# A change to a kernel

A Trainium2 kernel in raw Bass. Each change is traced through the code before it is run; then its result is given, and at the end why.

## The inputs

From the reference program:

~~~python
kernel_name = 'mk_perceiver_d2_seqx_r4_f1c90a'
~~~

The reference program's inputs, by name, type and shape:

~~~text
x: float32 [8, 64, 512]
ctx_1024: float32 [8, 1601, 256]
mask_BxS2_bf1: bool [8, 1601]
L0_xattn_Wq: float32 [512, 512]
L0_xattn_bq: float32 [512]
L0_xattn_Wk: float32 [256, 512]
L0_xattn_bk: float32 [512]
L0_xattn_Wv: float32 [256, 512]
L0_xattn_bv: float32 [512]
L0_xattn_Wkv_dca: float32 [256, 1024]
L0_xattn_bkv_dca: float32 [1024]
L0_xattn_qn_w: float32 [32]
L0_xattn_qn_b: float32 [32]
L0_xattn_kn_w: float32 [32]
L0_xattn_kn_b: float32 [32]
L0_xattn_kn_dca_w: float32 [32]
L0_xattn_kn_dca_b: float32 [32]
L0_xattn_Wo: float32 [512, 512]
L0_xattn_bo: float32 [512]
L0_attn_W_Q: float32 [16, 128, 512]
L0_attn_W_K: float32 [16, 128, 512]
L0_attn_W_V: float32 [16, 128, 512]
L0_attn_W_O: float32 [16, 512, 128]
L0_ffn_gate_w: float32 [8, 512]
L0_ffn_w_up: float32 [1408, 512]
L0_ffn_w_gate: float32 [1408, 512]
L0_ffn_w_down: float32 [512, 1408]
L0_ffn_up_A: float32 [8, 16, 512]
L0_ffn_up_B: float32 [8, 1408, 16]
L0_ffn_gate_A: float32 [8, 16, 512]
L0_ffn_gate_B: float32 [8, 1408, 16]
L0_ffn_down_A: float32 [8, 16, 1408]
L0_ffn_down_B: float32 [8, 512, 16]
L1_xattn_Wq: float32 [512, 2048]
L1_xattn_Wk: float32 [256, 1024]
L1_xattn_Wv: float32 [256, 1024]
L1_xattn_Wo: float32 [2048, 512]
L1_attn_w_qkv: float32 [2560, 512]
L1_attn_w_o: float32 [512, 2048]
L1_ffn_w_up: float32 [1024, 512]
L1_ffn_w_down: float32 [512, 1024]
~~~

## The kernel

This version passes the check below. Parts that the changes do not touch are left out, as marked.

~~~python
from contextlib import ExitStack
import numpy as np
import concourse.bass as bass
import concourse.mybir as mybir
F32 = mybir.dt.float32
F32R = mybir.dt.float32r
BF16 = mybir.dt.bfloat16
U8 = mybir.dt.uint8
U32 = mybir.dt.uint32
ALU = mybir.AluOpType
ACT = mybir.ActivationFunctionType
AX = mybir.AxisListType
P = 128
B, S, D = 8, 64, 512
# ... lines 15 to 51 left out
class Schedule:
    def __init__(self, steps):
        self.steps, self.part, self.place, self.counts = steps, None, {}, {}
    def begin(self, part):
        self.part = part
# ... lines 57 to 60 left out
    def find(self, part, step, name):
        bank, n = self.place[part, name]
        if part != "prologue":
            n = n + self.counts.get(("prologue", bank), 0) + self.counts.get(("body", bank), 0) * step
# ... lines 65 to 510 left out
def x0_main_attention(nc, c, d, ps, qT, wkv, bk, kn, ctxT, y, load_context, y_loaded, load_output):
    with Stage(nc, "x0b") as st:
# ... lines 513 to 582 left out
        apart = st.sem("apart")
# ... lines 584 to 595 left out
        with nc.Block() as block:
# ... lines 597 to 603 left out
            def _(pe):
                def make(seq, e):
# ... lines 606 to 609 left out
                    if kind == "Y":
# ... lines 611 to 614 left out
                        pe.sem_inc(apart, 1)
# ... lines 616 to 627 left out
                    if kind == "W":
# ... lines 629 to 645 left out
                    if kind == "V":
# ... lines 647 to 675 left out
                def step(part, seq, n):
# ... lines 677 to 734 left out
                    if t is not None:
# ... lines 736 to 742 left out
                        if kt == FULL:
                            pe.sem_inc(apart, 1)
# ... lines 745 to 752 left out
            def _(g_):
                def deviations(seq, half, j):
# ... lines 755 to 757 left out
                    g_.sem_inc(apart, 1)
# ... lines 759 to 764 left out
                def step(part, seq, n):
                    t = lagged(part, n, LAG_SUB)
                    if t is not None and t % KT and not (part == "last" and t >= LATE):
# ... lines 768 to 776 left out
                        g_.sem_inc(apart, 1)
# ... lines 778 to 903 left out
            def _(act):
                def take(seq, e):
# ... lines 906 to 923 left out
                    if e[0] == "W":
# ... lines 925 to 932 left out
                    if e[0] == "V":
# ... lines 934 to 1004 left out
def self_attention_0(nc, c, d):
    with Stage(nc, "a0") as st:
# ... lines 1007 to 1033 left out
        def window(h, text):
            return [(h + {"W": 1, "N": -1, "F": -1, "V": -1, "O": -2}.get(w[0], 0), w[0], int(w[1:] or 0))
                    for w in text.split()]
        FULL_WINDOW = "W0 P0 N W1 P1 O W2 P2 G F S V"
        STEPS = HA // 2 - 2
        def plan(part):
            if part == "prologue":
                return ([(0, "W", k) for k in range(3)] + window(0, "W0 P0 W1 P1 W2 P2 G S")
                        + window(1, "W0 P0 N W1 P1 W2 P2 G F S V"))
            if part == "body":
                return window(0, FULL_WINDOW) + window(1, FULL_WINDOW)
            return window(0, FULL_WINDOW) + window(1, "P0 N P1 O P2 G F S V") + window(2, "N O F V") + window(3, "O")
        sched = Schedule(STEPS)
        for part in ("prologue", "body", "last"):
# ... lines 1048 to 1064 left out
        def steps(eng, body):
            body("prologue", 0, 0)
# ... lines 1067 to 1069 left out
        with nc.Block() as block:
# ... lines 1071 to 1093 left out
            def _(pe):
# ... lines 1095 to 1103 left out
                def body(part, i, first):
                    for off, op, k in plan(part):
                        u, h = off % 2, first + off
                        nth = (i if part != "prologue" else -1) + (1 + off // 2)
                        if op in "WGPSFV":
                            out, done = wait_free(pe, part, i, (off, op, k))
                        if op == "W" and k == 0:
                            pe.wait_ge(wn_loaded[u], 48 * nth + 48)
                        if op == "G":
                            pe.wait_ge(won_loaded[u], 16 * nth + 16)
                        if op in "WG":
                            for j in range(DC):
                                src = wn[u][k][:, j * P:(j + 1) * P] if op == "W" else won[u][:, j, :]
# ... lines 1117 to 1144 left out
                        if op == "V":
# ... lines 1146 to 1151 left out
                        if op == "O":
# ... lines 1153 to 1162 left out
            def _(act):
# ... lines 1164 to 1168 left out
                def body(part, i, first):
                    for off, op, k in plan(part):
# ... lines 1171 to 1177 left out
                        if op == "W" and k == 2:
                            act.activation(wvT[u][:, :], src, ACT.Copy).then_inc(done, 1)
                        elif op == "W":
                            act.activation(wT[u][k][0][:, :], src, ACT.Copy).then_inc(wT_hi, 1)
                        if op == "G":
# ... lines 1183 to 1191 left out
                        if op == "V":
# ... lines 1193 to 1195 left out
            def _(v):
# ... lines 1197 to 1205 left out
                def body(part, i, first):
                    for off, op, k in plan(part):
                        u, h = off % 2, first + off
                        if op in "WGV":
                            if op == "W" and k == 2:
# ... lines 1211 to 1214 left out
                            hi_done, lo_done, n, (hi, lo) = {
                                "W": (wT_hi, wT_done, 2 * h + (k + 1), wT[u][k % 2]), "G": (wo_hi, wo_done, h + 1, woT[u]),
                                "V": (z_hi, z_done, h + 1, zT[u])}[op]
# ... lines 1218 to 1224 left out
                        if op == "N":
# ... lines 1226 to 1378 left out
def ffn_hidden(nc, c, d, ps, cb, mk, a0, ad, bdT):
    with Stage(nc, "fh") as st:
# ... lines 1381 to 1409 left out
        apart = st.sem("apart")
# ... lines 1411 to 1413 left out
        U, G, LOW = ps[:, 2, :], ps[:, 3, :], (ps[:, 4, :], ps[:, 5, :])
        def window(off, text):
            return [(off + {"W": 1, "w": 1, "L": 1, "l": 1, "A": -1}.get(w[0], 0), w[0], int(w[1:] or 0))
                    for w in text.split()]
        TILE = "U0 G0 W0 W1 w0 w1 U1 G1 A0 A1 L l D d"
        STEPS = (HT - 3) // 2
        assert HT == 2 * STEPS + 3
        def plan(part):
            if part == "prologue":
                return window(0, "W0 w0 W1 w1 L l") + window(1, "U0 G0 W0 W1 w0 w1 U1 G1 L l D d")
            if part == "body":
                return window(0, TILE) + window(1, TILE)
            return window(0, TILE) + window(1, "U0 G0 U1 G1 D d A0 A1") + window(2, "A0 A1")
        sched = Schedule(STEPS)
        for part in ("prologue", "body", "last"):
# ... lines 1429 to 1445 left out
        def steps(eng, body):
            body("prologue", 0, -1)
# ... lines 1448 to 1450 left out
        def nth_of_parity(part, i, off):
            return (i if part != "prologue" else -1) + (off + 1) // 2
        with nc.Block() as block:
            @block.sync
            def _(sp):
# ... lines 1456 to 1466 left out
                def reload(u, m):
                    sp.wait_ge(w_done, 3 * m - 3)
                    sp.sem_inc(apart, 1)
                    load(u, m)
                    sp.wait_ge(wd_done, m - 1)
                    sp.sem_inc(apart, 1)
# ... lines 1473 to 1481 left out
            def _(pe):
# ... lines 1483 to 1486 left out
                def body(part, i, first):
                    for off, op, k in plan(part):
                        u, h = (off + 1) % 2, first + off
                        nth = nth_of_parity(part, i, off)
                        if op in "WLD":
                            out, done = wait_free(pe, part, i, (off, op, k))
                            if op == "W" and k == 0:
# ... lines 1494 to 1496 left out
                            pe.sem_inc(apart, 1)
                            srcs = {"W": [wn[u][k][:, j * P:(j + 1) * P] for j in range(DC)],
# ... lines 1499 to 1503 left out
                        if op in "UG":
                            m = "UG".index(op)
                            bank, ready, read = ((U, u_ready, silu_done), (G, g_ready, prod_done))[m]
# ... lines 1507 to 1561 left out
            def _(g_):
                def body(part, i, first):
                    for off, op, k in plan(part):
                        u, h = (off + 1) % 2, first + off
                        if op == "G" and k == 1:
                            hi, lo = (a[:, bass.ds(h, 1), :].rearrange("p a n -> p (a n)") for a in mixed)
                            g_.wait_ge(both_done, h + 1)
                            g_.sem_inc(apart, 1)
                            g_.tensor_copy(hi, both[u][:, :]).then_inc(mixed_hi, 1)
                            g_.wait_ge(mixed_hi, h + 1)
                            g_.sem_inc(apart, 1)
# ... lines 1573 to 1575 left out
            def _(v):
# ... lines 1577 to 1585 left out
                def body(part, i, first):
                    for off, op, k in plan(part):
# ... lines 1588 to 1602 left out
                        if op == "G":
                            v.wait_ge(silu_done, 2 * h + k + 3)
                            v.wait_ge(g_ready, 2 * h + k + 1)
                            v.tensor_tensor(prod[k], silu[k], G, ALU.mult).then_inc(prod_done, 1)
                            v.wait_ge(prod_done, 2 * h + k + 3)
                            v.tensor_tensor(ch[u][k], prod[k], cb[k][:, :], ALU.mult).then_inc(ch_done, 1)
                            if k == 1:
                                v.wait_ge(ch_done, 2 * h + 2)
                                if part != "prologue":
                                    v.wait_ge(mixed_done, h)
                                    v.sem_inc(apart, 1)
# ... lines 1614 to 1659 left out
        part = lambda i: slice(i * H1 * HD1 // 4, (i + 1) * H1 * HD1 // 4)
# ... lines 1661 to 1732 left out
def x1_attention(nc, c, d, ps, qz, wkT, y, mask8, load_context, y_loaded, mask_loaded):
    with Stage(nc, "x1b") as st:
# ... lines 1735 to 1743 left out
        py = st.sb("py", [P, CC, COLS])
# ... lines 1745 to 1755 left out
        HERE = {1: ("Y", 2, 0), 3: ("Y", 2, 1), 5: ("Y", 3, 0), 6: ("Y", 3, 1), 7: ("Q", 1, 0), 8: ("Q", 1, 1)}
        AHEAD = {14: ("Q", 0, 0), 16: ("Q", 0, 1), 19: ("Y", 0, 0), 20: ("Y", 0, 1), 21: ("Y", 1, 0), 22: ("Y", 1, 1)}
# ... lines 1758 to 1765 left out
        def piece_parts(kind, i, ch):
            if kind == "Q":
# ... lines 1768 to 1770 left out
        def piece_width(kind, i):
            return COLS if kind == "Q" or QUADS1[i][1] > 1 else TAIL1
# ... lines 1773 to 1785 left out
        apart = st.sem("apart")
# ... lines 1787 to 1795 left out
        with nc.Block() as block:
# ... lines 1797 to 1905 left out
            def _(g_):
                def step(part, seq, par, n):
                    t = lagged(part, n, LAG_SUB)
                    if t is not None and t % KT:
# ... lines 1910 to 1918 left out
                        g_.sem_inc(apart, 1)
# ... lines 1920 to 2068 left out
def x1_output(nc, c, d, ps, zT):
    with Stage(nc, "x1c") as st:
        G = 2
        split_pair = lambda name, shape: [st.sb(f"{name}{i}", shape, F32R) for i in ("hi", "lo")]
        wo = [st.sb(f"wo{i}", [P, G, D]) for i in range(H1 // G)]
        w2 = [split_pair(f"w{u}", [P, G, D]) for u in range(2)]
        z2 = [split_pair(f"z{u}", [P, G, B * S]) for u in range(2)]
        loaded, projected = [st.sem(f"loaded{i}") for i in range(H1 // G)], st.sem("projected")
        w_hi, z_hi, w_done, z_done = st.sem("w_hi"), st.sem("z_hi"), st.sem("w_done"), st.sem("z_done")
        used = st.sem("used")
        with nc.Block() as block:
            @block.sync
            def _(sp):
                for i in range(H1 // G):
                    sp.dma_start(wo[i][:, :, :], d["L1_xattn_Wo"][i * G * P:(i + 1) * G * P, :]
                                 .rearrange("(h p) n -> p h n", p=P)).then_inc(loaded[i], 16)
            @block.tensor
            def _(pe):
                for i in range(H1 // G):
                    pe.wait_ge(w_done, i + 1)
                    pe.wait_ge(z_done, i + 1)
                    for t in range(T):
                        for j in range(G):
                            h = G * i + j
                            mm = matmul3(pe, ps[:, t, :], [a[:, j, t * P:(t + 1) * P] for a in z2[i % 2]],
                                         [a[:, j, :] for a in w2[i % 2]], start=(h == 0), stop=(h == H1 - 1))
                        if i == H1 // G - 1:
                            mm.then_inc(projected, 1)
                    if i < H1 // G - 1:
                        mm.then_inc(used, 1)
            @block.scalar
            def _(act):
                for i in range(H1 // G):
                    if i >= 2:
                        act.wait_ge(used, i - 1)
                    act.activation(z2[i % 2][0][:, :, :], zT[:, G * i:G * i + G, :], ACT.Copy).then_inc(z_hi, 1)
                    act.wait_ge(loaded[i], 16)
                    act.activation(w2[i % 2][0][:, :, :], wo[i][:, :, :], ACT.Copy).then_inc(w_hi, 1)
            @block.vector
            def _(v):
                for i in range(H1 // G):
                    v.wait_ge(z_hi, i + 1)
                    split(v, z2[i % 2][0][:, :, :], z2[i % 2][1][:, :, :], zT[:, G * i:G * i + G, :]).then_inc(z_done, 1)
                    v.wait_ge(w_hi, i + 1)
                    split(v, w2[i % 2][0][:, :, :], w2[i % 2][1][:, :, :], wo[i][:, :, :]).then_inc(w_done, 1)
                for t in range(T):
                    v.wait_ge(projected, t + 1)
                    v.tensor_tensor(c.X[:, t, :], c.X[:, t, :], ps[:, t, :], ALU.add)
HR, KVR, HDR = 32, 4, 64
PAIRSR = HR // KVR // 2
def self_attention_1(nc, c, d, load_after, gpsimd_after, scalar_after):
    with Stage(nc, "a1") as st:
        ps = st.psum()
        split_pair = lambda name, shape: [st.sb(f"{name}{i}", shape, F32R) for i in ("hi", "lo")]
        wn = [st.sb(f"wn{u}", [P, D]) for u in range(2)]
        won = [st.sb(f"won{u}", [P, DC, P]) for u in range(2)]
        wkvn = [st.sb(f"wkvn{k}", [HDR, D]) for k in range(2)]
        wT = [split_pair(f"wT{u}", [P, DC * P]) for u in range(2)]
        woT = [split_pair(f"woT{u}", [P, D]) for u in range(2)]
        wkT = split_pair("wkT", [P, DC, 2, HDR])
        wvT = st.sb("wvT", [P, DC, HDR])
        xT = split_pair("xT", [P, DC, B * S])
        zT = [split_pair(f"zT{u}", [P, B * S]) for u in range(2)]
        zeros = st.sb("zeros", [P, P], F32R)
        plain = [st.sb(f"plain{i}", [P, B * S]) for i in range(3)]
        straight = st.sb("straight", [P, B * S])
        crossed = st.sb("crossed", [P, B * S])
        cosine, sine = st.sb("cosine", [P, B * S]), st.sb("sine", [P, B * S])
        turn = st.sb("turn", [P, P])
        qT = [st.sb(f"qT{i}", [P, B * S]) for i in range(2)]
        kT = st.sb("kT", [P, B * S])
        vn = st.sb("vn", [P, T * HDR])
        pT = [st.sb(f"pT{u}", [P, T * P]) for u in range(2)]
        causal = st.sb("causal", [P, P])
        ln = NormTranspose(st, c, ps)
        sm = SmallSoftmax(st, HDR ** -0.5, causal[:, :].unsqueeze(1).broadcast_to([P, T, P]))
        wn_loaded = [st.sem(f"wn_loaded{u}") for u in range(2)]
        won_loaded = [st.sem(f"won_loaded{u}") for u in range(2)]
        kv_loaded, tables_loaded, zeroed = st.sem("kv_loaded"), st.sem("tables_loaded"), st.sem("zeroed")
        x_hi, x_done = st.sem("x_hi"), st.sem("x_done")
        wT_hi, wT_done = st.sem("wT_hi"), st.sem("wT_done")
        wo_hi, wo_done = st.sem("wo_hi"), st.sem("wo_done")
        kv_hi, kv_done = st.sem("kv_hi"), st.sem("kv_done")
        z_hi, z_done = st.sem("z_hi"), st.sem("z_done")
        v_done = st.sem("v_done")
        plain_done = st.sem("plain_done")
        straight_done = st.sem("straight_done")
        rotated = st.sem("rotated")
        apart = st.sem("apart")
        projected = st.sem("projected")
        full = [st.sem(f"full{i}") for i in range(4)]
        free = [st.sem(f"free{i}") for i in range(4)]
# ... lines 2161 to 2177 stand in the diff
        fills = lambda off, op, k: [] if op in "NO" else [(off, op, 0), (off, op, 1)] if op == "S" else [(off, op, k)]
        sched = Schedule(STEPS)
        for part in ("prologue", "body", "last"):
            sched.begin(part)
            fill = 0
            for entry in plan(part):
                for name in fills(*entry):
                    sched.add(name, fill % 4)
                    fill += 1
                if part == "body" and entry[1:] in (("B", 0), ("C", 0), ("A", 1)):
                    fill += 1
        def wait_free(pe, part, i, name):
            bank, n = sched.find(part, i, name)
            pe.wait_ge(free[bank], n + 1)
            return ps[:, bank, :], full[bank]
        def wait_full(eng, part, i, name):
            bank, n = sched.find(part, i, name)
            eng.wait_ge(full[bank], n + 1)
            return ps[:, bank, :], free[bank]
        def wait_copied(eng, part, i, name):
            bank, n = sched.find(part, i, name)
            eng.wait_ge(free[bank], n + 2)
        def head_no(part, i, off):
            return (i if part != "prologue" else -1) + (off + 2) // PAIRSR
        def rotation_no(part, i, off, k):
            return (1 + PAIRSR) * head_no(part, i, off) + (0 if k else 1 + (off + 2) % PAIRSR)
        def steps(eng, body):
            body("prologue", 0, -2)
            with eng.Fori(0, STEPS) as i:
                body("body", i, PAIRSR * i + 2)
            body("last", STEPS, PAIRS - 2)
        with nc.Block() as block:
            @block.sync
            def _(sp):
                w = d["L1_attn_w_qkv"]
                def load_query(u, m):
                    sp.dma_start(wn[u][:, :], w[bass.ds(m * P, P), :]).then_inc(wn_loaded[u], 16)
                def load_out(u, m):
                    sp.dma_start(won[u][:, :, :], d["L1_attn_w_o"][:, bass.ds(m * P, P)]
                                 .rearrange("(t p) n -> p t n", p=P)).then_inc(won_loaded[u], 16)
                def load_kv(g):
                    for k in range(2):
                        sp.dma_start(wkvn[k][:, :], w[bass.ds(g * HDR + (HR + KVR * k) * HDR, HDR), :]
                                     ).then_inc(kv_loaded, 16)
                def reload(u, m):
                    sp.wait_ge(wT_done, m - 1)
                    sp.sem_inc(apart, 1)
                    load_query(u, m)
                    sp.wait_ge(wo_done, m - 1)
                    sp.sem_inc(apart, 1)
                    load_out(u, m)
                load_kv(0)
                load_query(0, 0)
                for dst, src in ((turn, c.tables["turn"]), (cosine, c.tables["cosine"]), (sine, c.tables["sine"]),
                                 (causal, c.tables["causal"])):
                    sp.dma_start(dst[:, :], src).then_inc(tables_loaded, 16)
                load_query(1, 1)
                load_out(0, 0)
                load_out(1, 1)
                with sp.Fori(0, KVR - 1) as g:
                    sp.wait_ge(kv_done, 2 * g + 2)
                    sp.sem_inc(apart, 1)
                    load_kv(g + 1)
                    for j in range(PAIRSR):
                        reload(j % 2, PAIRSR * g + (j + 2))
                for j in range(2):
                    reload(j, PAIRS - 2 + j)
                load_after(sp)
            @block.gpsimd
            def _(g_):
                ln.gpsimd(g_)
                g_.wait_ge(tables_loaded, 64)
                def body(part, i, first):
                    for off, op, k in plan(part):
                        if op != "R":
                            continue
                        n = rotation_no(part, i, off, k)
                        src = plain[2 if k else off % 2]
                        g_.wait_ge(plain_done, n + 1)
                        g_.wait_ge(rotated, n + 1)
                        g_.sem_inc(apart, 1)
# ... lines 2259 to 2262 left out
            def _(pe):
# ... lines 2264 to 2273 left out
                def body(part, i, first):
                    for off, op, k in plan(part):
                        u, m, g = off % 2, first + off, head_no(part, i, off)
                        nth = (PAIRSR // 2 * i if part != "prologue" else -2) + (1 + off // 2)
# ... lines 2278 to 2280 left out
                        if op == "W":
                            pe.wait_ge(wn_loaded[u], 16 * nth + 16)
                            pe.sem_inc(apart, 1)
# ... lines 2284 to 2286 left out
                        if op == "G":
                            pe.wait_ge(won_loaded[u], 16 * nth + 16)
                            pe.sem_inc(apart, 1)
# ... lines 2290 to 2292 left out
                        if op == "A":
                            if k == 0:
                                pe.wait_ge(kv_loaded, 32 * g + 32)
                            pe.sem_inc(apart, 1)
# ... lines 2297 to 2306 left out
                                w = [a[:, :].rearrange("p (j e) -> p j e", j=DC) for a in wT[u]]
                            for j in range(DC):
                                mm = matmul3(pe, out, [a[:, j, :] for a in w], [a[:, j, :] for a in xT],
                                             start=(j == 0), stop=(j == DC - 1))
                            mm.then_inc(done, 1)
                        if op == "C":
                            pe.wait_ge(kv_done, 2 * g + 2)
                            pe.sem_inc(apart, 1)
                            for t in range(T):
                                for j in range(DC):
                                    mm = pe.matmul(out[:, t * HDR:(t + 1) * HDR], c.xT[:, j, t * P:(t + 1) * P],
                                                   wvT[:, j, :], start=(j == 0), stop=(j == DC - 1))
                            mm.then_inc(done, 1)
                        if op == "R":
                            pe.wait_ge(plain_done, rotation_no(part, i, off, k) + 1)
                            pe.matmul(out, turn[:, :], plain[2 if k else u][:, :], start=True, stop=True).then_inc(done, 1)
                        if op == "S":
                            pe.wait_ge(rotated, rotation_no(part, i, off, 0) + 2)
                            for _out, early in outs:
                                pe.sem_inc(early, 1)
                            for t in range(T):
                                for half in range(2):
                                    rows = slice(HDR * half, HDR * half + HDR)
                                    mm = pe.matmul(outs[half][0][:, t * P:(t + 1) * P], qT[u][rows, t * P:(t + 1) * P],
                                                   kT[rows, t * P:(t + 1) * P], start=True, stop=True)
                                    if t == T - 1:
                                        mm.then_inc(sm.scores_ready, 1)
                        if op == "F":
                            pe.wait_ge(sm.probs_ready, 2 * m + k + 1)
                            pe.sem_inc(apart, 1)
                            for t in range(T):
                                mm = pe.transpose(out[:, t * P:(t + 1) * P], sm.probs[k][:, t, :], c.ident[:, :])
                            mm.then_inc(done, 1)
                        if op == "V":
                            for half in range(2):
                                wait_copied(pe, part, i, (off, "F", half))
                            pe.wait_ge(v_done, g + 1)
                            pe.sem_inc(apart, 1)
                            for t in range(T):
                                for half in range(2):
                                    mm = pe.matmul(out[HDR * half:HDR * half + HDR, t * P:(t + 1) * P],
                                                   vn[:, t * HDR:(t + 1) * HDR], pT[half][:, t * P:(t + 1) * P],
                                                   start=True, stop=True)
                            mm.then_inc(done, 1)
                        if op == "O":
                            pe.wait_ge(z_done, m + 1)
                            pe.wait_ge(wo_done, m + 1)
                            final = part == "last" and off == 1
                            for t in range(T):
                                mm = matmul3(pe, ps[:, 4 + t, :], [a[:, t * P:(t + 1) * P] for a in zT[u]],
                                             [a[:, :] for a in woT[u]], start=False, stop=final, skip_group_check=True)
                                if final:
                                    mm.then_inc(projected, 1)
                steps(pe, body)
            @block.scalar
            def _(act):
                ln.scalar(act)
                for t in range(T):
                    act.wait_ge(ln.xT_done, t + 1)
                    act.activation(xT[0][:, :, t * P:(t + 1) * P], c.xT[:, :, t * P:(t + 1) * P], ACT.Copy
                                   ).then_inc(x_hi, 1)
                def body(part, i, first):
                    for off, op, k in plan(part):
                        u, m, g = off % 2, first + off, head_no(part, i, off)
                        if op in "NOR":
                            continue
                        if op == "S":
                            for half in range(2):
                                sm.scalar_exp(act, half, 2 * m + half)
                            continue
                        src, done = wait_full(act, part, i, (off, op, k))
                        if op == "W":
                            act.activation(wT[u][0][:, :], src, ACT.Copy).then_inc(wT_hi, 1)
                        if op == "G":
                            act.activation(woT[u][0][:, :], src, ACT.Copy).then_inc(wo_hi, 1)
                        if op == "A":
                            both = src[:, 0:DC * HDR].rearrange("p (j n) -> p j n", n=HDR)
                            if k == 0:
                                for half in range(2):
                                    act.activation(wkT[0][:, :, half, :], both, ACT.Copy).then_inc(kv_hi, 1)
# ... lines 2387 to 2392 stand in the diff
                        if op == "C":
                            act.activation(vn[:, :], src[:, 0:T * HDR], ACT.Copy).then_inc(done, 1)
                            wait_copied(act, part, i, (off, op, k))
                            act.sem_inc(v_done, 1)
                        if op == "F":
                            act.sem_inc(sm.probs_flipped, 1)
                            act.activation(pT[k][:, :], src, ACT.Copy).then_inc(done, 1)
                        if op == "V":
                            act.activation(zT[u][0][:, :], src, ACT.Copy).then_inc(z_hi, 1)
                steps(act, body)
                scalar_after(act)
            @block.vector
            def _(v):
                for sem in (*free, rotated):
                    v.sem_inc(sem, 1)
                v.memset(zeros[:, :].bitcast(F32), 0.0).then_inc(zeroed, 1)
                ln.vector(v)
                for t in range(T):
                    v.wait_ge(x_hi, t + 1)
                    rows = slice(t * P, (t + 1) * P)
                    split(v, xT[0][:, :, rows], xT[1][:, :, rows], c.xT[:, :, rows]).then_inc(x_done, 1)
                v.wait_ge(tables_loaded, 64)
                def body(part, i, first):
                    for off, op, k in plan(part):
                        u, m, g = off % 2, first + off, head_no(part, i, off)
                        if op in "WGV":
                            src, done = wait_full(v, part, i, (off, op, k))
                            hi_done, lo_done, (hi, lo) = {"W": (wT_hi, wT_done, wT[u]), "G": (wo_hi, wo_done, woT[u]),
                                                          "V": (z_hi, z_done, zT[u])}[op]
                            v.wait_ge(hi_done, m + 1)
                            split(v, hi[:, :], lo[:, :], src).then_inc(done, 1)
                            wait_copied(v, part, i, (off, op, k))
                            v.sem_inc(lo_done, 1)
                        if op == "A":
                            if k == 0:
                                src, done = wait_full(v, part, i, (off, op, k))
                                v.wait_ge(kv_hi, 2 * g + 2)
                                both = src[:, 0:DC * HDR].rearrange("p (j n) -> p j n", n=HDR)
                                split(v, wkT[0][:, :, 0, :], wkT[1][:, :, 0, :], both)
                                split(v, wkT[0][:, :, 1, :], wkT[1][:, :, 1, :], both).then_inc(done, 1)
                            wait_copied(v, part, i, (off, op, k))
                            v.sem_inc(kv_done, 1)
                        if op == "R":
                            n = rotation_no(part, i, off, k)
                            src, done = wait_full(v, part, i, (off, op, k))
                            v.wait_ge(rotated, n + 1)
                            v.tensor_tensor(crossed[:, :], src, sine[:, :], ALU.mult).then_inc(done, 1)
                            wait_copied(v, part, i, (off, op, k))
                            v.wait_ge(straight_done, n + 1)
                            v.tensor_tensor((kT if k else qT[u])[:, :], straight[:, :], crossed[:, :], ALU.add
                                            ).then_inc(rotated, 1)
                        if op == "S":
                            for half in range(2):
                                src, done = wait_full(v, part, i, (off, op, half))
                                sm.vector_before_exp(v, src, half, 2 * m + half, released=done)
                        if op == "N":
                            for half in range(2):
                                sm.vector_after_exp(v, half, 2 * m + half)
                steps(v, body)
                for t in range(T):
                    v.wait_ge(projected, t + 1)
                    v.tensor_tensor(c.X[:, t, :], c.X[:, t, :], ps[:, 4 + t, :], ALU.add)
HI = 1024
LEVELS = 127.0
ROUND = 1.5 * 2.0 ** 23
FLOOR = 1e-5
def self_attention_1_and_ffn(nc, c, d):
    with Stage(nc, "fw") as st:
        wn = [st.sb(f"wn{k}", [P, 4096]) for k in range(2)]
        hada = st.sb("hada", [P, P])
        signed = [st.sb(f"signed{i}", [P, 4, P], F32R) for i in range(8)]
        wsum = st.sb("wsum", [P, 2])
        scrap = st.sb("scrap", [P, 4096], BF16)
        loaded, hada_loaded = [st.sem(f"loaded{k}") for k in range(2)], st.sem("hada_loaded")
        signs_done, sums_done = st.sem("signs_done"), st.sem("sums_done")
        def load(sp):
            sp.dma_start(hada[:, :], c.tables["hadamard"]).then_inc(hada_loaded, 16)
            sp.dma_start(wn[0][:, :].rearrange("p (t n) -> p t n", n=D), d["L1_ffn_w_up"].rearrange("(t p) n -> p t n", p=P)
                         ).then_inc(loaded[0], 16)
            sp.dma_start(wn[1][:, :].rearrange("p (t n) -> p t n", n=HI), d["L1_ffn_w_down"].rearrange("(t p) n -> p t n", p=P)
# ... lines 2473 to 2489 left out
def ternary_ffn(nc, c, d, wn, signed, wsum, loaded, signs_done, sums_done, low):
    with Stage(nc, "tf") as st:
# ... lines 2492 to 2515 left out
        W, Y = ps[:, 2:4, :], ps[:, 6:8, :]
# ... lines 2517 to 2521 left out
        with nc.Block() as block:
# ... lines 2523 to 2530 left out
            def _(pe):
# ... lines 2532 to 2542 left out
                def transform(n):
# ... lines 2544 to 2559 left out
                    for o in range(2 if down else 1):
                        for j in range(8 if down else 4):
# ... lines 2562 to 2565 left out
                            pe.matmul(W[:, bank, :], x2[0][:, j, :], rhs, start=(j == 0), stop=False)
                            mm = pe.matmul(W[:, bank, :], x2[1][:, j, :], rhs, start=False, stop=(j == (7 if down else 3)))
# ... lines 2568 to 2660 left out
            def _(v):
# ... lines 2662 to 2666 left out
                def transform(n):
# ... lines 2668 to 2677 left out
                    raw = both(W) if down else W[:, ups(n) % 2, :]
# ... lines 2679 to 2776 left out
~~~

## The check

Each version is built for the chip and then run in the instruction-level simulator with its race detector on. The run must end, and the outputs must be finite and agree with the reference within bounds. A version can fail by a data race, a semaphore race, a deadlock, NaN or inf, wrong values, a read of memory that it has not written, or a refusal by the build. The simulator fills memory that was never written with NaN and refuses most reads of bytes that still belong to an earlier tile. The race detector takes semaphore waits and drains, with what follows from them, as order. Queue order serves between TensorE's matmuls and transposes, except in the row-tile case below; on another engine it does not order a compute instruction's write after an earlier compute instruction's read, whatever the distance. It also counts as data races, when nothing orders them, two engines on one PSUM bank and 32-partition quadrant, reads included; two matmuls from different row tiles of one tiling mode into one bank and quadrant; and two Pool instructions in which different Q7 cores both read or both write the same 16 partitions, the cores being counted from each operand's start partition. A wait on an engine's compute instruction covers its earlier compute instructions. Most reads of SBUF or PSUM bytes last written under another tensor's name are refused, padding included.

## Change 1, to the kernel above

~~~diff
--- before.py
+++ after.py
@@ -2161,17 +2161,17 @@
         def window(off, text):
             return [(off + {"W": 1, "Q": 1, "A": 1, "N": -1, "F": -1, "V": -1, "O": -2}.get(w[0], 0), w[0], int(w[1:] or 0))
                     for w in text.split()]
-        HEAD = "N R1 R0 W O F0 F1 G S V C Q"
-        INNER = "N R0 W O F0 F1 G S V Q"
-        TAIL = "N R0 W A0 O F0 F1 G A1 S"
+        HEAD = "N R1 R0 W O F0 F1 Q G S V C"
+        INNER = "N R0 W O F0 F1 Q G S V"
+        TAIL = ("N R0 W A0 O F0 F1", "Q G A1 S V")
         PAIRS = KVR * PAIRSR
         STEPS = KVR - 1
         def plan(part):
             if part == "prologue":
-                return (window(1, "A0 A1 W") + window(2, "B") + window(1, "Q") + window(2, "R1 R0 W G S C Q")
-                        + window(3, "N R0 W G F0 F1 S V Q"))
+                return (window(1, "A0 A1 W") + window(2, "B") + window(1, "Q") + window(2, "R1 R0 W Q G S C")
+                        + window(3, "N R0 W F0 F1 Q G S V"))
             if part == "body":
-                return (window(0, INNER) + window(1, TAIL) + window(2, "B") + window(1, "V Q") + window(2, HEAD)
+                return (window(0, INNER) + window(1, TAIL[0]) + window(2, "B") + window(1, TAIL[1]) + window(2, HEAD)
                         + window(3, INNER))
             return (window(0, INNER) + window(1, "N R0 O F0 F1 G S V") + window(2, "N O F0 F1 V")
                     + window(3, "O"))
@@ -2387,6 +2387,11 @@
                             else:
                                 act.activation(wvT[:, :, :], both, ACT.Copy).then_inc(done, 1)
                         if op in "BQ":
+                            if op == "B" and part != "prologue":
+                                act.wait_ge(rotated, rotation_no(part, i, off, 1) - PAIRSR + 1)
+                            if op == "Q" and not (part == "prologue" and off < 4):
+                                act.wait_ge(rotated, rotation_no(part, i, off - 2, 0) + 2)
+                            act.sem_inc(apart, 1)
                             act.activation(plain[2 if op == "B" else u][:, :], src, ACT.Copy).then_inc(done, 1)
                             wait_copied(act, part, i, (off, op, k))
                             act.sem_inc(plain_done, 1)
~~~

### Trace

1. Hunk one rewrites the window strings. In `HEAD` and `INNER`, `Q` moves from the end to just after `F1`, ahead of `G` and `S`. `TAIL` becomes two strings, and in the body `window(2, "B")` moves between them, so `B` and `Q` now precede `G A1 S V`. This touches fill banks 0 to 3, `full`/`free`, and the order of `plain`, `wT`, `wkT`, `wvT`, `vn`. Hunk two adds, on the scalar queue before the copy into `plain`, a wait on `rotated` for `B` (not in the prologue), one for `Q` (not for the first two), and `act.sem_inc(apart, 1)`.

2. Expanding the offsets (W, Q, A +1; N, F, V −1; O −2), with PAIRSR 4, PAIRS 16, STEPS 3.
Prologue: A0@2 A1@2 W@2 B@2 Q@2 R1@2 R0@2 W@3 Q@3 G@2 S@2 C@2 N@2 R0@3 W@4 F@2 Q@4 G@3 S@3 V@2.
Body: N@-1 R0@0 W@1 O@-2 F@-1 Q@1 G@0 S@0 V@-1 | N@0 R0@1 W@2 A0@2 O@-1 F@0 | B@2 | Q@2 G@1 A1@2 S@1 V@0 | N@1 R1@2 R0@2 W@3 O@0 F@1 Q@3 G@2 S@2 V@1 C@2 | N@2 R0@3 W@4 O@1 F@2 Q@4 G@3 S@3 V@2.
Last: the first INNER again, then the unchanged windows. Every name is unique within its part, so `place` does not collide.

3. Do the fill numbers still work? The body has 9+5+1+6+11+9 = 41 fills, plus three skips after B, A1 and C, giving 44. The skip test matches `("B", 0)`, `("C", 0)`, `("A", 1)`, all still present. The prologue has 22 fills. The two S halves take consecutive fills, hence different banks, so the two 64-row tiles of one S never share a bank. Each fill waits `pe.wait_ge(free[bank], n + 1)`, so no bank is handed over early, whatever its position.

4. Does `plain_done` still number the rotations? PE waits `rotation_no(...) + 1`. Prologue copies: B gives 1, Q m=0 gives 2, m=1 gives 3, m=2 gives 4. Rotations: R1 n=0 wants 1, R0 m=0 n=1 wants 2, m=1 wants 3, m=2 (body off 0, i=0: 0+1+2=3) wants 4. Body i=0: Q@1 gives 5, and R0@1 has n=4, wanting 5. B gives 6, and R1@2 has n=5, wanting 6. Q@2 gives 7, and R0@2 has n=6. B still precedes Q@2, which is what the split TAIL preserves. The numbering holds.

5. Is `plain` overwritten while PE or gpsimd reads it? `rotated` starts at 1 from `v.sem_inc(sem, 1)`, so rotation n leaves it at n+2. That increment follows `wait_copied` on the R matmul's product and `straight_done` from gpsimd, so it covers both readers.
For B in body i, the threshold is 5(i+1) − 4 + 1 = 5i+2. The previous R1 is n=5i, which leaves exactly 5i+2.
For Q, the previous user of `plain[u]` is the pair at off−2. Q@1: off −1 gives n=5i+2, threshold 5i+4. Q@2: n=5i+3, 5i+5. Q@3: n=5i+4, 5i+6. Q@4: head i+1, n=5i+6, 5i+8. Prologue Q@4: n=1, threshold 3. Last Q@1, i=3: n=17, threshold 19, which is the R0@3 of body i=2. All are exact. The skipped prologue Q@2 and Q@3 are first writes of `plain[0]` and `plain[1]`.

6. Can these waits deadlock the scalar queue? Q@3 needs R0@1 and Q@4 needs R0@2; each stands earlier in the plan. Those rotations need only work that stands earlier on the scalar queue, the plain copies among it. PE, scalar, vector and gpsimd all walk the same plan, so among these printed dependencies every wait points backwards.

7. Does B before A1 starve B? `wkT` comes from A0 alone: the scalar copies `wkT[0]`, vector splits into `wkT[1]`, then `v.sem_inc(kv_done, 1)` makes 2g+1. PE's own wait for B lies in lines 2297 to 2306, which are left out. Were it 2g+2, PE would stop at B with A1 behind it on its own queue. The printed C has its own `pe.wait_ge(kv_done, 2 * g + 2)`, which would be redundant in the old order (A0, A1, B, C) had B already waited for both. That hints at 2g+1 but does not prove it, so this is the residual risk.

8. `wkT` and `wvT` overwrites: A0 of head i+1 follows B of head i on PE, and the writers wait on A0's `full`. The PSUM page of the Trainium skill says matmuls complete in program order, so earlier PE reads are finished. A1 writes `wvT` after the C of the old head in the same way. C of head i+1 waits kv_done 2i+4, reached at A1@2 two windows earlier.

9. `wT`: W@3 fills `wT[1]`, then Q@3 reads it. W@1 of the body follows the prologue's Q@3, and W@2 follows Q@4. Each W is on PE after the Q that last read that parity, so the copies wait behind that read. `woT`: G@1 follows O@-1, G@2 follows O@0, G@3 follows O@1. Every G still comes after the O reading that slot.

10. `kT`: R1@2 follows S@1 on PE, and vector writes `kT` only after R1's `full`. `qT[u]` is guarded likewise. `vn`: V@1 stands before C@2 in HEAD, and V@2 comes after C. `pT`: V@-1 precedes F@0, V@0 precedes F@1, V@1 precedes F@2. The order N, F, S for the shared softmax buffers is unchanged; its helper's lines are left out.

11. Do the sync loads still arrive? A0 in body i needs `load_kv(i+1)`, which waits kv_done 2i+2, from the previous head's A1, and earlier reloads reaching wo_done 4i, from G m=4i−1, at off 1 of body i−1. W@3 (m=4i+5) sits behind a load needing wo_done 4i+3, from G@0 in INNER. W@4 (m=4i+6) needs kv_done 2i+4 and wo_done 4i+4, from A1@2 and G@1, both in TAIL[1], before window 3. None points forward.

12. The new scalar instructions: the added `sem_inc(apart, 1)` is on a semaphore that no printed line waits on, which PE, sync and gpsimd already raise. `rotated` is raised by vector alone, by its one `sem_inc` first and by compute instructions after it, so no wait on it is ambiguous. The copy's operands are unchanged, so no legality question arises.

13. Weighing: the riskiest new access is the earlier scalar write into `plain`, closed by `act.wait_ge(rotated, rotation_no(part, i, off - 2, 0) + 2)` and its B twin, both with exact thresholds. The one unresolved possibility is a deadlock at B from the unprinted PE wait; the separate C wait speaks against it. The forecast is a pass.

Verdict before the run: it passes the check (chance of passing: 83 in 100).

### Result

The version passed the check. It also gave the right result on a Trainium2 chip.

## Why change 1 passed

A near version failed with a data race:

~~~text
RaceCondition: Single-core race (core 0)
WRITE(a1_plain2) without proper synchronization with prior op READ(a1_plain2) which is Pool instruction #661, but this WRITE is only synchronized with Pool instructions through #660.
Prior Instruction I-23240 :  PL TensorTensor out=[dt.float32@a1_straight_set:[[512, 128], [1, 512]]] in=[dt.float32@a1_plain2_set:[[512, 128], [1, 512]], dt.float32@a1_cosine_set:[[512, 128], [1, 512]]] op=AluOpType.mult  update:S[a1_straight_done]++1
Current Instruction I-24422 : ACT Activation out=[dt.float32@a1_plain2_set:[[512, 128], [1, 512]]] in=[dt.float32@a1_ps_set+1536:[[4096, 128], [1, 512]], 0, 1, 0] func=ActivationFunctionType.Copy  update:S[a1_free3]++1
~~~

From that version to this one:

~~~diff
--- before.py
+++ after.py
@@ -2164,5 +2164,5 @@
         HEAD = "N R1 R0 W O F0 F1 Q G S V C"
         INNER = "N R0 W O F0 F1 Q G S V"
-        TAIL = ("N R0 W A0 O F0 F1 Q", "G A1 S V")
+        TAIL = ("N R0 W A0 O F0 F1", "Q G A1 S V")
         PAIRS = KVR * PAIRSR
         STEPS = KVR - 1
~~~

`plain_done` is a bare count, so copies into `plain` must finish in the order the rotations number them. R1 waits `rotation_no(...) + 1`. In body i=0 its n is 5, so it needs 6, and the sixth copy must be B. The string `TAIL = ("N R0 W A0 O F0 F1", "Q G A1 S V")` with `window(2, "B")` between its halves makes B the sixth and Q the seventh.

The near version ended the first half in Q. Q then gave the sixth count, and gpsimd's R1 could pass with B's copy into `plain[2]` still to come. B's own `act.wait_ge(rotated, ...)` asks only 5i+2, the previous head's R1, so nothing orders B after this head's early read. The message fits: a Pool read of `a1_plain2` into `a1_straight`, then an ACT write of `a1_plain2` raising `a1_free3`. In the near body, B is fill 15, bank 3, and 1536 is 3 × 512; here it is fill 14, bank 2. That #661 is this head's R1 is likely, since the older R1 is covered by 5i+2.

Reuse of `plain` is closed by the added `rotated` waits, whose thresholds are exact. The rule comes from the code; the message reports the race.

The trace in hindsight. The forecast was right. Step 4 decided it: "B still precedes Q@2, which is what the split TAIL preserves" is the property the near version lacked. Step 5 rightly closed the reuse of `plain`; step 13 named that as the riskiest point and left out the count order.

Step 8 is false in "two windows earlier": A1@2 stands in `window(1, TAIL[1])` and C@2 in the next one, `window(2, HEAD)`. The conclusion stands, as A1 is still ahead.

Step 7 rested on the left-out PE wait before B and guessed 2g+1; the pass settles that B before A1 does not hang there. Step 10 left the softmax helper's lines open; the run found no fault in them.

To carry over. When a plan is reordered and one counting semaphore serves several buffers, number the increments in the new order and check that each waiter's count is reached by the copy into its own buffer. Then check each overwrite against that buffer's last reader.
